# A change to a kernel

A Trainium2 kernel in raw Bass. Each change is traced through the code before it is run; then its result is given, and at the end why.

## The inputs

The reference program's inputs, by name, type and shape:

~~~text
x: float32 [16, 256, 512]
ctx_1024: float32 [16, 256, 512]
g_xattn: float32 [1]
g_ffn: float32 [1]
L0_xattn_Wq: float32 [512, 512]
L0_xattn_Wkv: float32 [512, 1024]
L0_ffn_gate_w: float32 [512, 8]
L0_ffn_gate_b: float32 [8]
L0_ffn_w1: float32 [8, 512, 512]
L0_ffn_b1: float32 [8, 512]
L0_ffn_w2: float32 [8, 512, 512]
L0_ffn_b2: float32 [8, 512]
L0_ffn_w3: float32 [8, 512, 512]
L0_ffn_b3: float32 [8, 512]
~~~

## The kernel

This version passes the check below. Parts that the changes do not touch are left out, as marked.

~~~python
from contextlib import ExitStack
import numpy as np
import concourse.bass as bass
from concourse import mybir
F32 = mybir.dt.float32
F32R = mybir.dt.float32r
I32 = mybir.dt.int32
U32 = mybir.dt.uint32
BF16 = mybir.dt.bfloat16
ALU = mybir.AluOpType
ACT = mybir.ActivationFunctionType
AX_X = mybir.AxisListType.X
P = 128
B, S, D, E = 16, 256, 512, 8
TOK = B * S
TOPK = 2
DC = D // P
RC = S // P
TILE = 352
CHUNKS = [(a, min(P, TILE - a)) for a in range(0, TILE, P)]
TH = len(CHUNKS)
EXPERTS_OWN = (TH * D + DC * D + 3 * DC * TILE) * 4 + 224
TILES_MAX = -(-TOK // TILE)
NT_MIN = -(-TOK * TOPK // TILE)
NT = (TOK * TOPK + E * (TILE - 1)) // TILE
REGION = TILES_MAX * TILE
NSLOT = E * REGION
GLO = 32
EPS = 1e-5
SCALE = 1.0 / float(np.sqrt(D))
def need(eng, sem, value):
    if not isinstance(value, int) or value > 0:
        eng.wait_ge(sem, value)
def exists(m, count):
    return not isinstance(m, int) or 0 <= m < count
def pipeline(eng, body, first, loop_first, loop_end, end):
    assert (loop_end - loop_first) % 2 == 0
    for i in range(first, loop_first):
        body(i, i % 2)
    with eng.Fori(loop_first, loop_end - 1, 2) as i:
        body(i, loop_first % 2)
        body(i + 1, (loop_first + 1) % 2)
    for i in range(loop_end, end):
        body(i, i % 2)
WARM = 14
BATCHES = (-1, 3, 13, B - 1)
AHEAD = 4
QB = 32
NQ = P // QB
BY_BLOCKS = 4
GATE_BLOCKS = 12
# ... lines 52 to 57 stand in the diff
    return not isinstance(m, int) or 0 <= m < GATE_BLOCKS
def late(m):
    return not isinstance(m, int) or 0 <= m < LATE_GATE
def in_time(m):
    return isinstance(m, int) and LATE_GATE <= m < B
def by_pe(m):
    return isinstance(m, int) and GATE_BLOCKS <= m < B
def tile_pipeline(eng, body, tiles):
    with eng.Fori(2, tiles - AHEAD) as j:
        body(j, AHEAD + 1)
    for left in range(AHEAD, 0, -1):
        body(tiles - left, left)
def has_tile(ahead, left):
    return ahead < left
def flamingo_block(nc, x, x_t, ctx_t, g_xattn, g_ffn, wq_t, wk_t, wv, gate_w, gate_b,
                   w1, w2, w3, b1, b2, b3, out, xn2_dram, slot_tok, slot_w):
    x_v = x.rearrange("b (p c) d -> b p c d", p=P)
    out_v = out.rearrange("b (p c) d -> b p c d", p=P)
    xn2_v = xn2_dram.rearrange("(b p c) d -> b p c d", c=RC, p=P)
    slot_pair = nc.dram_tensor("slot_pair", (NSLOT, 2), U32).ap()
    rows_dram = nc.dram_tensor("rows_dram", (TILE, D), F32).ap()
    w_dram = [w1, w2, w3]
    W_IN = [16 * NQ, 16, 16]
    b_dram = [b1, b2, b3]
    with ExitStack() as ctx:
        def sem(name):
            return ctx.enter_context(nc.semaphore(name))
        def alloc(stack, name, shape, dt):
            return stack.enter_context(nc.sbuf_tensor(name, shape, dt))
        ident = alloc(ctx, "ident", [P, P], F32)
        tri = alloc(ctx, "tri", [P, P], F32)
        ident_half = alloc(ctx, "ident_half", [P, P], BF16)
        tri_half = alloc(ctx, "tri_half", [P, P], BF16)
        ones_half = alloc(ctx, "ones_half", [P, P], BF16)
        tg_attn = alloc(ctx, "tg_attn", [P, 1], F32)
        tg_ffn = alloc(ctx, "tg_ffn", [P, 1], F32)
        g_raw = alloc(ctx, "g_raw", [P, 2], F32)
        wq_mean = alloc(ctx, "wq_mean", [P, DC, 2], F32)
        iota_i = alloc(ctx, "iota_i", [P, E], I32)
        ebase_i = alloc(ctx, "ebase_i", [P, E], I32)
        jidx_i = alloc(ctx, "jidx_i", [P, NT], I32)
        thr = alloc(ctx, "thr", [P, TILES_MAX], F32)
        thr_e = alloc(ctx, "thr_e", [P, 2, E, TILES_MAX], F32)
        first_row = alloc(ctx, "first_row", [P, NT], F32)
        iota_e = alloc(ctx, "iota_e", [P, E], F32)
        ebase = alloc(ctx, "ebase", [P, E], F32)
        jidx = alloc(ctx, "jidx", [P, NT], F32)
        tokall = alloc(ctx, "tokall", [P, B * RC], U32)
        base = alloc(ctx, "base", [P, RC, E], F32)
        table = alloc(ctx, "table", [P, NT, 2], I32)
        extra = alloc(ctx, "extra", [P, 1], I32)
        tile_onehot = alloc(ctx, "tile_onehot", [P, E, NT], F32)
# ... lines 110 to 115 stand in the diff
            wq_raw = alloc(tmp, "wq_raw", [P, DC, D], F32)
            wk_raw = alloc(tmp, "wk_raw", [P, DC, D], F32)
            wv_raw = alloc(tmp, "wv_raw", [P, DC, D], F32)
            wq_hi = alloc(tmp, "wq_hi", [P, DC, D], F32R)
            wq_lo = alloc(tmp, "wq_lo", [P, DC, D], F32R)
            wk_hi = alloc(tmp, "wk_hi", [P, DC, D], F32R)
            wk_lo = alloc(tmp, "wk_lo", [P, DC, D], F32R)
        x_all = alloc(ctx, "x_all", [P, B, RC, D], F32)
        with ExitStack() as ph:
            a_hi = alloc(ph, "a_hi", [P, DC, D], F32R)
            a_lo = alloc(ph, "a_lo", [P, DC, D], F32R)
            wv_hi = alloc(ph, "wv_hi", [P, DC, D], F32R)
            wv_lo = alloc(ph, "wv_lo", [P, DC, D], F32R)
            c_raw = alloc(ph, "c_raw", [P, DC, S], F32)
            c_hi = alloc(ph, "c_hi", [P, DC, S], F32R)
            c_lo = alloc(ph, "c_lo", [P, DC, S], F32R)
            qa_hi = alloc(ph, "qa_hi", [P, DC, S], F32R)
            qa_lo = alloc(ph, "qa_lo", [P, DC, S], F32R)
            v_hi = alloc(ph, "v_hi", [P, RC, D], F32R)
            v_lo = alloc(ph, "v_lo", [P, RC, D], F32R)
            pexp = alloc(ph, "pexp", [P, RC, S], F32)
            pt_hi = alloc(ph, "pt_hi", [P, RC, S], F32R)
            pt_lo = alloc(ph, "pt_lo", [P, RC, S], F32R)
            xt_raw = alloc(ph, "xt_raw", [P, DC, S], F32)
            xt_hi = alloc(ph, "xt_hi", [P, DC, S], F32R)
            xt_lo = alloc(ph, "xt_lo", [P, DC, S], F32R)
            zeros = alloc(ph, "zeros", [P, NSLOT // P], F32)
            alloc(ph, "xg_room", [P, TH * D - NSLOT // P], F32)
            gate_rows = alloc(ph, "gate_rows", [P, S // QB, P], F32)
            gt_raw = alloc(ph, "gt_raw", [P, DC, S], F32)
            alloc(ph, "experts_own_room", [P, EXPERTS_OWN // 4 - TH * D - S // QB * P - DC * S], F32)
            gt_hi = alloc(ph, "gt_hi", [P, DC, S], F32R)
            gt_lo = alloc(ph, "gt_lo", [P, DC, S], F32R)
            xn2 = alloc(ph, "xn2", [P, RC, D], F32)
            gw_raw = alloc(ph, "gw_raw", [P, DC, E], F32)
            gw = alloc(ph, "gw", [P, DC, GLO + E], F32R)
            gb = alloc(ph, "gb", [E, 1], F32)
            st1 = alloc(ph, "st1", [P, RC, 6], F32)
            mv1 = alloc(ph, "mv1", [P, RC, 2], F32)
            rn1 = alloc(ph, "rn1", [P, 4, RC], F32)
            st2 = alloc(ph, "st2", [P, RC, 6], F32)
            mv2 = alloc(ph, "mv2", [P, RC, 2], F32)
            rn2 = alloc(ph, "rn2", [P, 4, RC], F32)
            mhalf = alloc(ph, "mhalf", [P, RC], F32)
            smax = alloc(ph, "smax", [P, RC], F32)
            nbias = alloc(ph, "nbias", [P, RC], F32)
            ssum = alloc(ph, "ssum", [P, RC], F32)
            rsum = alloc(ph, "rsum", [P, RC], F32)
            coef = alloc(ph, "coef", [P, RC], F32)
            logit_low = alloc(ph, "logit_low", [E, S], F32)
            logit = alloc(ph, "logit", [E, S], F32)
            gmax = alloc(ph, "gmax", [E, 1], F32)
            gsum = alloc(ph, "gsum", [E, 2], F32)
            probs = alloc(ph, "probs", [E, S], F32)
            top = alloc(ph, "top", [P, RC, E], F32)
            topi = alloc(ph, "topi", [P, RC, E], U32)
            oh = alloc(ph, "oh", [P, RC, TOPK, E], F32)
            ind = alloc(ph, "ind", [P, RC, E], BF16)
            full = alloc(ph, "full", [P, RC, E], F32)
            prod = alloc(ph, "prod", [P, RC, TOPK, E], F32)
            pos = alloc(ph, "pos", [P, RC, TOPK], F32)
            slot_u = alloc(ph, "slot_u", [P, NSEND, RC * TOPK], U32)
            pair = alloc(ph, "pair", [P, NSEND, RC * TOPK, 2], U32)
            ntile = alloc(ph, "ntile", [P, E], F32)
            cum = alloc(ph, "cum", [P, E], F32)
            onesE = alloc(ph, "onesE", [P, E], F32)
            le = alloc(ph, "le", [P, NT, E - 1], F32)
            lep = alloc(ph, "lep", [P, NT, E - 1], F32)
            tile_e = alloc(ph, "tile_e", [P, NT], F32)
            tile_prev = alloc(ph, "tile_prev", [P, NT], F32)
            row1 = alloc(ph, "row1", [P, NT], F32)
            row2 = alloc(ph, "row2", [P, 1], F32)
            before = alloc(ph, "before", [P, E], F32)
            ntile_all = alloc(ph, "ntile_all", [P, E], F32)
            passed = alloc(ph, "passed", [P, E - 1], F32)
        with ExitStack() as ph:
            w_raw = [alloc(ph, f"w_raw{n}", [P, DC, D], F32) for n in range(2)]
            w_hi0 = alloc(ph, "w_hi0", [P, DC, D], F32R)
            w_lo0 = alloc(ph, "w_lo0", [P, DC, D], F32R)
            w_raw.append(alloc(ph, "w_raw2", [P, DC, D], F32))
            w_hi1 = alloc(ph, "w_hi1", [P, DC, D], F32R)
            w_hi2 = alloc(ph, "w_hi2", [P, DC, D], F32R)
            w_lo2 = alloc(ph, "w_lo2", [P, DC, D], F32R)
            wb = alloc(ph, "wb", [P, TILE, 2], F32)
            et_hi = alloc(ph, "et_hi", [P, DC, TILE], F32R)
            et_lo = alloc(ph, "et_lo", [P, DC, TILE], F32R)
            alloc(ph, "xt_rest", [P, (3 * DC * S + RC * S - 2 * TILE - 2 * DC * TILE)], F32)
            xg = alloc(ph, "xg", [P, TH, D], F32)
            w_lo1 = alloc(ph, "w_lo1", [P, DC, D], F32R)
            h = alloc(ph, "h", [P, DC, TILE], F32)
            h_hi0 = alloc(ph, "h_hi0", [P, DC, TILE], F32R)
            h_lo0 = alloc(ph, "h_lo0", [P, DC, TILE], F32R)
            bias = [alloc(ph, f"bias{n}", [P, DC], F32) for n in range(3)]
            idx = alloc(ph, "idx", [P, TH, 2], U32)
            nb3 = alloc(ph, "nb3", [P, DC], F32)
            wsum = alloc(ph, "wsum", [P, 1], F32)
            acc = alloc(ph, "acc", [P, DC], F32)
            h_hi1 = alloc(ph, "h_hi1", [P, DC, TILE], F32R)
            h_lo1 = alloc(ph, "h_lo1", [P, DC, TILE], F32R)
            xq = alloc(ph, "xq", [P, TILE // QB, P], F32)
            et = alloc(ph, "et", [P, DC, TILE], F32)
            h_hi, h_lo = [h_hi0, h_hi1], [h_lo0, h_lo1]
            w_hi, w_lo = [w_hi0, w_hi1, w_hi2], [w_lo0, w_lo1, w_lo2]
        with ExitStack() as ph:
            vs_rest = alloc(ph, "vs_rest", [P, DC, E], F32)
            v3 = alloc(ph, "v3", [P, DC, 3, E], BF16)
            v_rows = alloc(ph, "v_rows", [P, 2, D], F32)
            v24 = alloc(ph, "v24", [3 * E, D], BF16)
            ind24 = alloc(ph, "ind24", [3 * E, TOK], BF16)
        bank = [ctx.enter_context(nc.psum_tensor(f"bank{n}", [P, 512], F32)) for n in range(8)]
        bS = bank[0]
        bQ = [bank[1], bank[2]]
        bV = [bank[3], bank[4]]
        bG = [bank[5], bank[6]]
        bR = bank[7]
        bA = [bank[3], bank[4], bank[5], bank[6]]
        def layer_banks(n, m):
            first = {(0, 0): (0, 1, 2, 6), (0, 1): (4, 5, 6, 0), (1, 0): (0, 1, 2, 3),
                     (2, 0): (4, 5, 6, 0), (1, 1): (1, 2, 3, 7)}
            own = (0, 1, 2, 3) if n == 1 else (4, 5, 6, 7)
            return [bank[b] for b in (first.get((n, m), own) if isinstance(m, int) else own)]
        def row_banks(m):
            first = {0: (1, 2, 0), 1: (4, 5, 3), 2: (1, 2, 3)}
            return [bank[b] for b in (first.get(m, (0, 1, 2)) if isinstance(m, int) else (0, 1, 2))]
        first_qa = [bank[0], bank[1], bank[2], bank[7]]
        def gate_banks(m):
            return [bank[4], bank[5]] if isinstance(m, int) and m == B - 1 else bG
        R_LOGIT = bR[0:E, 0:S]
        R_LOGIT_LOW = bR[GLO:GLO + E, 0:S]
        R_PROB = bR[:, 256:256 + RC * E]
        R_RANK = bR[:, 288:288 + RC * E]
        R_TOT = bR[:, 304:304 + RC * E]
        s_iota = sem("s_iota")
        s_pool_const = sem("s_pool_const")
        s_conv = sem("s_conv")
        s_half = sem("s_half")
        s_zero = sem("s_zero")
        s_zero_dma = sem("s_zero_dma")
        s_small = sem("s_small")
        s_tanh = sem("s_tanh")
        s_wq_in = [sem(f"s_wq_in{n}") for n in range(DC)]
        s_wk_in = [sem(f"s_wk_in{n}") for n in range(DC)]
        s_wv_in = sem("s_wv_in")
        s_wq_hi, s_wk_hi, s_wv_hi, s_gw_hi = sem("s_wq_hi"), sem("s_wk_hi"), sem("s_wv_hi"), sem("s_gw_hi")
        s_wq_lo, s_wk_lo, s_wv_lo, s_gw_lo = sem("s_wq_lo"), sem("s_wk_lo"), sem("s_wv_lo"), sem("s_gw_lo")
        a_mm, a_his, a_los = sem("a_mm"), sem("a_his"), sem("a_los")
        x_in, c_in = sem("x_in"), sem("c_in")
        ln1_stat, ln1_small, xt_in = sem("ln1_stat"), sem("ln1_small"), sem("xt_in")
        s_gw_zero = sem("s_gw_zero")
        s_wq_sum, s_wq_mean = sem("s_wq_sum"), sem("s_wq_mean")
        ln2_stat, ln2_small, xn2_ready = sem("ln2_stat"), sem("ln2_small"), sem("xn2_ready")
        c_his, c_los = sem("c_his"), sem("c_los")
        xt_his, xt_los = sem("xt_his"), sem("xt_los")
        qa_done, qa_his, qa_los = sem("qa_done"), sem("qa_his"), sem("qa_los")
        sc_done, nbias_ready, exp_done = sem("sc_done"), sem("nbias_ready"), sem("exp_done")
        tp_done, pt_his, pt_los = sem("tp_done"), sem("pt_his"), sem("pt_los")
        v_done, v_his, v_los = sem("v_done"), sem("v_his"), sem("v_los")
        pv_done, coef_ready, x2_done, xn2_out = sem("pv_done"), sem("coef_ready"), sem("x2_done"), sem("xn2_out")
        gate_rows_in, gt_ready = sem("gate_rows_in"), sem("gt_ready")
        tg_done, gt_his, gt_los = sem("tg_done"), sem("gt_his"), sem("gt_los")
        gate_done, gmax_ready, gexp_done, probs_ready = sem("gate_done"), sem("gmax_ready"), sem("gexp_done"), sem("probs_ready")
        pt8_done, top_step, rank_done, slot_step = sem("pt8_done"), sem("top_step"), sem("rank_done"), sem("slot_step")
        pair_sent = [sem(f"pair_sent{n}") for n in range(NSEND)]
        v_acc = sem("v_acc")
        early_step, table_step = sem("early_step"), sem("table_step")
        w_in = [sem(f"w_in{n}") for n in range(3)]
        b_in = [sem(f"b_in{n}") for n in range(3)]
        w_his = [sem(f"w_his{n}") for n in range(3)]
        w_los = [sem(f"w_los{n}") for n in range(3)]
        w_first_hi, w_first_lo = sem("w_first_hi"), sem("w_first_lo")
        idx_in, wb_in, gathered = sem("idx_in"), sem("wb_in"), sem("gathered")
        rows_out, xq_in, et_ready = sem("rows_out"), sem("xq_in"), sem("et_ready")
        te_done, et_his, et_los = sem("te_done"), sem("et_his"), sem("et_los")
        l_done = [sem(f"l_done{n}") for n in range(3)]
        relu_done = [sem(f"relu_done{n}") for n in range(2)]
        h_his = [sem(f"h_his{n}") for n in range(2)]
        h_los = [sem(f"h_los{n}") for n in range(2)]
# ... lines 293 to 298 stand in the diff
        o_done, out_sent = sem("o_done"), sem("out_sent")
        res_dve, res_copied, res_pool = sem("res_dve"), sem("res_copied"), sem("res_pool")
        NTOP, NSTEP = 6, 9
        NEARLY, NTAB = 11, 17
        waited = {name: sem(f"waited_{name}") for name in ("sp", "act", "pool", "dve", "pe")}
        def buf(m, parity):
            return m - KNOWN + 1 if isinstance(m, int) and m > KNOWN else parity
        def sends_by_end(n):
            return sum(1 for m in range(B) if buf(m, m % 2) == n)
        PAIRS = B // 2
        turn_banks = [bank[2], bank[3]]
        out_banks = [bank[n] for n in (4, 5, 6, 7, 0, 1)]
        def by_pool(n):
            return n >= 8 and n % 4 == 3
        def pool_rows(n):
            return sum(1 for i in range(n) if by_pool(i))
        def dve_rows(n):
            return n - pool_rows(n)
        def wait_alone(eng, name):
            eng.sem_inc(waited[name], 1)
        def tiles_in_use(eng):
            eng.wait_ge(table_step, NTAB)
            return eng.value_load(extra[0:1, 0:1], min_val=0, max_val=NT - NT_MIN) + NT_MIN
        def by_token(t):
            return t[:].rearrange("p k (q c) -> p k c q", c=RC)
        def by_row(t):
            return t[:].rearrange("p k (c q) -> p k c q", c=RC)
        block = ctx.enter_context(nc.Block())
        @block.sync
        def _(sp):
            for n in range(DC):
                sp.dma_start(wq_raw[:, n], wq_t[:, n]).then_inc(s_wq_in[n], 16)
                sp.dma_start(wk_raw[:, n], wk_t[:, n]).then_inc(s_wk_in[n], 16)
            sp.dma_start(xt_raw[:], x_t[0]).then_inc(xt_in, 16)
            sp.dma_start(c_raw[:], ctx_t[0]).then_inc(c_in, 16)
            sp.dma_start(wv_raw[:], wv).then_inc(s_wv_in, 16)
            sp.dma_start(g_raw[:, 0:1], g_xattn.rearrange("(a n) -> a n", a=1).broadcast_to([P, 1])).then_inc(s_small, 16)
            sp.dma_start(g_raw[:, 1:2], g_ffn.rearrange("(a n) -> a n", a=1).broadcast_to([P, 1])).then_inc(s_small, 16)
            for q in range(NQ):
                sp.dma_start(gw_raw[q * QB:(q + 1) * QB], gate_w[:, q].rearrange("(i k) e -> i k e", k=DC)).then_inc(s_small, 16)
            sp.dma_start(gb[:], gate_b.rearrange("(e n) -> e n", n=1)).then_inc(s_small, 16)
            sp.dma_start(x_all[:, 0], x_v[0]).then_inc(x_in, 16)
            sp.wait_ge(s_zero, 1)
            zero_rows = slot_pair.rearrange("(h p n) a -> h p (n a)", h=2, p=P)
            for n in range(2):
                sp.dma_start(zero_rows[n], zeros[:].bitcast(U32)).then_inc(s_zero_dma, 16)
            def store_xn2(m):
                need(sp, xn2_ready, RC * (m + 1))
                sp.dma_start(xn2_v[bass.ds(m, 1)].rearrange("a p c d -> p a c d"),
                             xn2[:].rearrange("p (a c) d -> p a c d", a=1)).then_inc(xn2_out, 16)
            def load_gate_rows(m):
                need(sp, xn2_out, 16 * (m + 1))
                need(sp, gt_ready, m)
                for q in range(NQ):
                    rows = xn2_dram[bass.ds(m * S, S), q * P:(q + 1) * P].rearrange("(g b) d -> b g d", b=QB)
                    sp.dma_start(gate_rows[q * QB:(q + 1) * QB], rows).then_inc(gate_rows_in, 16)
            def batch(b, parity):
                if exists(b + 1, B) and not (isinstance(b, int) and b + 1 == 0):
                    need(sp, c_los, b + 1)
                    sp.dma_start(c_raw[:], ctx_t[b + 1] if isinstance(b, int) else
                                 ctx_t[bass.ds(b + 1, 1)].rearrange("a p c s -> (a p) c s")).then_inc(c_in, 16)
                if exists(b + 3, B):
                    need(sp, x_in, (b + 3) * 16)
                    if isinstance(b, int) and b + 3 == 2:
                        sp.wait_ge(a_mm, DC)
                        sp.wait_ge(s_wv_lo, 1)
                    sp.dma_start(x_all[:, bass.ds(b + 3, 1)], x_v[bass.ds(b + 3, 1)].rearrange("a p c d -> p a c d")
                                 ).then_inc(x_in, 16)
                if exists(b - 1, B):
                    store_xn2(b - 1)
                if exists(b + 2, B) and not (isinstance(b, int) and b + 2 == 0):
                    need(sp, xt_los, b + 2)
                    sp.dma_start(xt_raw[:], x_t[b + 2] if isinstance(b, int) else
                                 x_t[bass.ds(b + 2, 1)].rearrange("a p c s -> (a p) c s")).then_inc(xt_in, 16)
                if by_dve(b - 1):
                    load_gate_rows(b - 1)
            batch(-2, 0)
            pipeline(sp, batch, *BATCHES)
            def load_w(n, m):
                need(sp, w_los[n], m)
                wait_alone(sp, "sp")
                e = sp.value_load(table[0:1, bass.ds(m, 1), 0:1], min_val=0, max_val=E - 1)
                def load():
                    if n > 0:
                        sp.dma_start(w_raw[n][:], w_dram[n][bass.ds(e, 1)].rearrange("a p c d -> (a p) c d")
                                     ).then_inc(w_in[n], 16)
                    else:
                        for q in range(NQ):
                            rows = w_dram[0][bass.ds(e, 1), :, q].rearrange("a (i k) d -> i (a k) d", k=DC)
                            sp.dma_start(w_raw[0][q * QB:(q + 1) * QB], rows).then_inc(w_in[0], 16)
                if isinstance(m, int) and m == 0:
                    load()
                    return
                previous = sp.value_load(table[0:1, bass.ds(m - 1, 1), 0:1], min_val=0, max_val=E - 1)
                with sp.If(e != previous):
                    load()
                with sp.Else():
                    sp.sem_inc(w_in[n], W_IN[n])
            def load_b(n, m):
                if n < 2:
                    need(sp, relu_done[n], DC * m)
                else:
                    need(sp, part_done, m)
                wait_alone(sp, "sp")
                e = sp.value_load(table[0:1, bass.ds(m, 1), 0:1], min_val=0, max_val=E - 1)
# ... lines 404 to 414 stand in the diff
                r = sp.value_load(table[0:1, bass.ds(m, 1), 1:2], min_val=0, max_val=NSLOT - TILE)
                sp.dma_start(wb[:].rearrange("p n a -> p (n a)").bitcast(U32),
                             slot_pair[bass.ds(r, TILE)].rearrange("(o n) a -> o (n a)", o=1).broadcast_to([P, 2 * TILE])
                             ).then_inc(wb_in, 16)
# ... lines 419 to 444 stand in the diff
                need(sp, xq_in, 16 * NQ * (m - BY_BLOCKS))
                wait_alone(sp, "sp")
                full = TILE // P
                sp.dma_start(rows_dram[0:full * P].rearrange("(c p) d -> p c d", p=P), xg[:, 0:full]).then_inc(rows_out, 16)
                sp.dma_start(rows_dram[full * P:], xg[0:TILE - full * P, full]).then_inc(rows_out, 16)
            def load_quarters(m):
                need(sp, rows_out, 32 * (m - BY_BLOCKS + 1))
                wait_alone(sp, "sp")
                need(sp, et_ready, m - BY_BLOCKS)
                wait_alone(sp, "sp")
                for q in range(NQ):
                    rows = rows_dram[:, q * P:(q + 1) * P].rearrange("(g b) d -> b g d", b=QB)
                    sp.dma_start(xq[q * QB:(q + 1) * QB], rows).then_inc(xq_in, 16)
            def tile(j, left):
                if has_tile(1, left):
                    load_w(2, j + 1)
                    load_b(1, j + 1)
                if has_tile(2, left):
                    load_w(1, j + 2)
                    load_b(0, j + 2)
                by_blocks = not isinstance(j, int) or j + 3 >= BY_BLOCKS
                if has_tile(3, left) and by_blocks:
                    store_rows(j + 3)
                if has_tile(4, left):
                    load_idx(j + 4)
                if has_tile(3, left):
                    if by_blocks:
                        load_quarters(j + 3)
                    load_w(0, j + 3)
                if has_tile(1, left):
                    load_b(2, j + 1)
                    load_wb(j + 1)
            tile(0, AHEAD + 1)
            tile(1, AHEAD + 1)
            tiles = tiles_in_use(sp)
            for n in range(NSEND):
                sp.wait_ge(pair_sent[n], 16 * RC * TOPK * sends_by_end(n))
            tile_pipeline(sp, tile, tiles)
            for b in range(B):
                sp.wait_ge(res_dve, dve_rows(RC * (b + 1)))
                need(sp, res_pool, pool_rows(RC * (b + 1)))
                sp.dma_start(out_v[b], x_all[:, b]).then_inc(out_sent, 16)
            sp.wait_ge(out_sent, 16 * B)
        @block.gpsimd
        def _(pool):
            pool.memset(zeros[:], 0.0).then_inc(s_zero, 1)
            pool.memset(ident[:], 0.0).then_inc(s_iota, 1)
            pool.memset(ones_half[:], 1.0).then_inc(s_pool_const, 1)
            pool.memset(tri[:], 1.0).then_inc(s_iota, 1)
# ... lines 494 to 499 left out
                               pattern=[[1, P]], channel_multiplier=-1).then_inc(s_pool_const, 1)
            pool.iota(iota_i[:], pattern=[[1, E]], base=0, channel_multiplier=0).then_inc(s_iota, 1)
            pool.iota(ebase_i[:], pattern=[[REGION, E]], base=0, channel_multiplier=0).then_inc(s_iota, 1)
            pool.iota(jidx_i[:], pattern=[[1, NT]], base=0, channel_multiplier=0).then_inc(s_iota, 1)
            pool.iota(tokall[:].rearrange("p (b c) -> p b c", c=RC), pattern=[[S, B], [1, RC]], base=0, channel_multiplier=RC).then_inc(s_iota, 1)
            pool.wait_ge(s_pool_const, 5)
            def inverse_deviation(mv, rn, done, m):
                wait_alone(pool, "pool")
                pool.tensor_scalar(rn[:, 0, :], mv[:, :, 1], EPS, None, ALU.add).then_inc(done, 1)
                pool.wait_ge(done, 4 * m + 1)
                pool.tensor_tensor(rn[:, 1, :], rn[:, 0, :], mhalf[:], ALU.pow).then_inc(done, 1)
                pool.wait_ge(done, 4 * m + 2)
                wait_alone(pool, "pool")
            def norm1_scale(m):
                need(pool, ln1_stat, RC * (m + 1))
                need(pool, exp_done, RC * m)
                inverse_deviation(mv1, rn1, ln1_small, m)
                pool.tensor_scalar(rn1[:, 2, :], rn1[:, 1, :], SCALE, None, ALU.mult).then_inc(ln1_small, 1)
                pool.tensor_scalar(rn1[:, 3, :], rn1[:, 1, :], -SCALE, None, ALU.mult).then_inc(ln1_small, 1)
            def norm2_scale(m):
                need(pool, ln2_stat, RC * (m + 1))
                need(pool, xn2_ready, RC * m)
                inverse_deviation(mv2, rn2, ln2_small, m)
                pool.tensor_scalar(rn2[:, 2, :], mv2[:, :, 0], -1.0, None, ALU.mult).then_inc(ln2_small, 1)
                pool.wait_ge(ln2_small, 4 * m + 3)
                pool.tensor_tensor(rn2[:, 3, :], rn2[:, 2, :], rn2[:, 1, :], ALU.mult).then_inc(ln2_small, 1)
            def context_low(m):
                need(pool, c_his, m + 1)
                pool.tensor_tensor(c_lo[:], c_raw[:], c_hi[:].bitcast(F32), ALU.subtract).then_inc(c_los, 1)
            def send_pairs(m, parity):
                k = buf(m, parity)
                need(pool, slot_step, NSTEP * (m + 1))
                if isinstance(m, int) and m == 0:
                    pool.wait_ge(s_zero_dma, 32)
                wait_alone(pool, "pool")
                for n in range(RC * TOPK):
                    pool.indirect_dma_start(slot_pair, bass.IndirectOffsetOnAxis(ap=slot_u[:, k, n:n + 1], axis=0),
                                            pair[:, k, n], None).then_inc(pair_sent[k], 16)
            def batch(b, parity):
                if isinstance(b, int) and b == BATCHES[0]:
                    context_low(0)
                    norm1_scale(0)
                elif exists(b + 1, B):
                    norm1_scale(b + 1)
                    context_low(b + 1)
                if isinstance(b, int) and b == KNOWN + 2:
                    gather(0)
                if exists(b - 2, B):
                    send_pairs(b - 2, parity)
# ... lines 549 to 555 stand in the diff
                    need(pool, te_done, TH * m)
                else:
                    need(pool, rows_out, 32 * (m - BY_BLOCKS))
                wait_alone(pool, "pool")
# ... lines 560 to 566 stand in the diff
                    pool.wait_ge(gate_done, B)
                    pool.wait_ge(xn2_out, 16 * B)
                for k in range(2):
                    pool.wait_ge(h_his[n], 2 * m + k + 1)
                    pool.tensor_tensor(h_lo[n][:, 2 * k:2 * k + 2], h[:, 2 * k:2 * k + 2],
                                       h_hi[n][:, 2 * k:2 * k + 2].bitcast(F32), ALU.subtract).then_inc(h_los[n], 1)
            for n in range(DC):
                pool.wait_ge(s_wk_hi, n + 1)
                pool.tensor_tensor(wk_lo[:, n], wk_raw[:, n], wk_hi[:, n].bitcast(F32), ALU.subtract
                                   ).then_inc(s_wk_lo, 1)
            pipeline(pool, batch, *BATCHES)
            gather(1)
            send_pairs(B - 3, (B - 3) % 2)
            norm2_scale(B - 1)
            gather(2)
            send_pairs(B - 2, (B - 2) % 2)
            h_low(1, 0)
            h_low(0, 1)
            gather(3)
            send_pairs(B - 1, (B - 1) % 2)
            h_low(1, 1)
            h_low(0, 2)
            gather(4)
            def tile(j, left):
                if has_tile(3, left):
                    gather(j + 3)
            tiles = tiles_in_use(pool)
            pool.wait_ge(xn2_out, 16 * B)
            tile_pipeline(pool, tile, tiles)
            for n in filter(by_pool, range(B * RC)):
                pool.wait_ge(res_copied, pool_rows(n + 1))
                row = x_all[:, n // RC, n % RC]
                pool.tensor_tensor(row, v_rows[:, (n // 4) % 2], row, ALU.add).then_inc(res_pool, 1)
        @block.scalar
        def _(act):
            def exp(m):
                need(act, nbias_ready, 2 * (m + 1))
                need(act, tp_done, m)
                for c in range(RC):
                    act.activation(pexp[:, c], bS[:, c * S:(c + 1) * S], ACT.Exp, bias=nbias[:, c:c + 1],
                                   scale=rn1[:, 2, c:c + 1], accum_out=ssum[:, c:c + 1]).then_inc(exp_done, 1)
            def xt_high(m):
                act.wait_ge(xt_in, 16 * (m + 1))
                need(act, qa_done, 2 * m)
                act.activation(by_row(xt_hi), by_token(xt_raw), ACT.Copy).then_inc(xt_his, 1)
            def v_high(m):
                need(act, pv_done, 2 * m)
                for k in range(RC):
                    need(act, v_done, 2 * m + k + 1)
# ... lines 616 to 653 left out
            def norm2(m):
# ... lines 655 to 658 left out
                for c in range(RC):
                    act.activation(xn2[:, c], x_all[:, bass.ds(m, 1), c].rearrange("p a d -> p (a d)"),
# ... lines 661 to 736 left out
            def et_high(m, chunks=range(TH)):
                need(act, l_done[0], 2 * m)
                if not isinstance(m, int):
                    act.wait_ge(et_ready, m - BY_BLOCKS + 1)
                    act.activation(et_hi[:], et[:], ACT.Copy).then_inc(et_his, TH)
                    return
                for c in chunks:
                    a, n = CHUNKS[c]
                    act.wait_ge(te_done, TH * m + c + 1)
# ... lines 746 to 754 left out
            et_high(0, range(2, TH))
# ... lines 756 to 802 left out
        def _(dve):
# ... lines 804 to 822 left out
            def stats(src_batch, st, mv, done, step_sem_base):
                wait_alone(dve, "dve")
                for c in range(RC):
                    dve.bn_stats(st[:, c], x_all[:, bass.ds(src_batch, 1), c].rearrange("p a d -> p (a d)")
# ... lines 827 to 829 left out
                for c in range(RC):
                    dve.bn_aggr(mv[:, c], st[:, c]).then_inc(done, 1)
            def low(dst, src, hi, done):
                dve.tensor_tensor(dst, src, hi.bitcast(F32), ALU.subtract).then_inc(done, 1)
# ... lines 834 to 868 left out
            def slots(m, parity):
                k = buf(m, parity)
                dve.wait_ge(rank_done, m + 1)
                dve.tensor_copy(ind_all[:, bass.ds(m, 1)].rearrange("p a c r e -> p (a c) r e"),
# ... lines 873 to 888 left out
                dve.tensor_copy(both[:, :, :, 0], tokall[:, bass.ds(m * RC, RC)].unsqueeze(2).broadcast_to([P, RC, TOPK])
# ... lines 890 to 915 left out
            def attended(m):
# ... lines 917 to 921 left out
                for c in range(RC):
                    row = x_all[:, bass.ds(m, 1), c].rearrange("p a d -> p (a d)")
# ... lines 924 to 986 left out
            def link(ins, done, step):
                step[0] += 1
                ins.then_inc(done, 1)
                dve.wait_ge(done, step[0])
            def tile_list(do, first, n, passed):
# ... lines 992 to 994 left out
                do(dve.tensor_reduce(tile_e[:, first:first + n], le[:, 0:n], AX_X, ALU.add))
# ... lines 996 to 1005 left out
            def write_table(do, first, n):
                rows = slice(first, first + n)
                do(dve.scalar_tensor_tensor(out=table[:, rows, 1], in0=tile_e[:, rows], scalar=float(REGION),
                                            in1=row1[:, 0:n], op0=ALU.mult, op1=ALU.add))
                do(dve.tensor_copy(table[:, rows, 0], tile_e[:, rows]))
                do(dve.tensor_tensor(tile_onehot[:, :, rows], tile_e[:, rows].unsqueeze(1).broadcast_to([P, E, n]),
# ... lines 1012 to 1066 left out
            def transpose_blocks(m):
                dve.wait_ge(xq_in, 16 * NQ * (m - BY_BLOCKS + 1))
                need(dve, et_his, TH * m)
                dve.transpose(et[:].rearrange("p k (g b) -> p g k b", b=QB),
                              xq[:].rearrange("p g (i k) -> p g k i", k=DC)).then_inc(et_ready, 1)
            def et_low(m, chunks=range(TH)):
                if not isinstance(m, int):
                    dve.wait_ge(et_his, TH * (m + 1))
                    dve.tensor_tensor(et_lo[:], et[:], et_hi[:].bitcast(F32), ALU.subtract).then_inc(et_los, TH)
                    return
                for c in chunks:
                    a, n = CHUNKS[c]
                    dve.wait_ge(et_his, TH * m + c + 1)
# ... lines 1080 to 1090 left out
            def weighted_sum(m, last=False):
# ... lines 1092 to 1106 left out
                dve.tensor_tensor(v_add[:], part[:].unsqueeze(1).broadcast_to([P, E, DC]),
                                  tile_onehot[:, :, bass.ds(m, 1)].broadcast_to([P, E, DC]), ALU.mult
# ... lines 1109 to 1119 left out
            et_low(0, range(2, TH))
# ... lines 1121 to 1183 left out
        def _(pe):
            def split_product(out_ap, left, right, done=None):
# ... lines 1186 to 1191 left out
                if done is not None:
                    last.then_inc(done, 1)
# ... lines 1194 to 1196 left out
            def transpose_rows(src, banks, done):
                for dc in range(DC):
# ... lines 1199 to 1201 left out
                    if dc % 2 == 1:
                        last.then_inc(done, 1)
# ... lines 1204 to 1207 left out
            for c in range(DC):
# ... lines 1209 to 1214 left out
                for n in range(DC):
                    rows = slice(n * P, (n + 1) * P)
                    pe.matmul(bA[n][:], wq_hi[:, c, rows], wk_lo[:, c], start=False, stop=False)
                    last = pe.matmul(bA[n][:], wq_lo[:, c, rows], wk_hi[:, c], start=False, stop=(c == DC - 1))
# ... lines 1219 to 1256 left out
            def xn2_transposes(m):
                need(pe, xn2_ready, RC * (m + 1))
                need(pe, gt_los, 2 * m)
                if isinstance(m, int) and m == B - 1:
                    need(pe, et_los, TH + 2)
                transpose_rows(xn2, gate_banks(m), tg_done)
            def x_times_a(m, between=None):
                need(pe, xt_los, m + 1)
                if isinstance(m, int) and m == 0:
                    for c in range(DC):
                        pe.wait_ge(a_los, c + 1)
                        for n in range(DC):
                            rows = slice(n * P, (n + 1) * P)
                            out = first_qa[n][:, 0:S]
                            pe.matmul(out, a_hi[:, c, rows], xt_hi[:, c], start=(c == 0), stop=False)
                            pe.matmul(out, a_hi[:, c, rows], xt_lo[:, c], start=False, stop=False)
                            last = pe.matmul(out, a_lo[:, c, rows], xt_hi[:, c], start=False, stop=(c == DC - 1))
# ... lines 1274 to 1300 left out
            def gate_transposes(m):
                need(pe, probs_ready, m + 1)
                wait_alone(pe, "pe")
                for c in range(RC):
                    rows = slice(c, None, RC) if by_dve(m) else slice(c * P, (c + 1) * P)
                    last = pe.transpose(R_PROB[:, c * E:(c + 1) * E], probs[:, rows], ident[0:E, 0:E])
# ... lines 1307 to 1347 left out
            def layer1_first():
                need(pe, et_los, TH)
                for k in range(2):
                    pe.wait_ge(w_first_lo if k == 0 else w_los[0], 1)
                    for oc in range(2):
                        z = layer_banks(0, 0)[oc][:, 0:TILE]
                        rows = slice(oc * P, (oc + 1) * P)
                        for i in range(2 * k, 2 * k + 2):
                            pe.matmul(z, w_hi[0][:, i, rows], et_hi[:, i], start=(i == 0), stop=False)
                            pe.matmul(z, w_hi[0][:, i, rows], et_lo[:, i], start=False, stop=False)
                            last = pe.matmul(z, w_lo[0][:, i, rows], et_hi[:, i], start=False, stop=(i == DC - 1))
                last.then_inc(l_done[0], 1)
            def layer1_half(m, k):
                need(pe, w_los[0], m + 1)
                need(pe, et_los, TH * (m + 1))
# ... lines 1363 to 1372 left out
            def layer2_first():
                for k in range(2):
                    pe.wait_ge(w_first_lo if k == 0 else w_los[1], 2 - k)
                    need(pe, h_los[0], k + 1)
                    for oc in range(2):
                        z = layer_banks(1, 0)[oc][:, 0:TILE]
                        rows = slice(oc * P, (oc + 1) * P)
                        for i in range(2 * k, 2 * k + 2):
                            pe.matmul(z, w_hi[1][:, i, rows], h_hi[0][:, i], start=(i == 0), stop=False)
                            pe.matmul(z, w_hi[1][:, i, rows], h_lo[0][:, i], start=False, stop=False)
                            last = pe.matmul(z, w_lo[1][:, i, rows], h_hi[0][:, i], start=False, stop=(i == DC - 1))
                last.then_inc(l_done[1], 1)
            def layer2_half(m, k, left=AHEAD + 1):
                need(pe, w_los[1], m + 1)
                need(pe, h_los[0], 2 * (m + 1))
                if isinstance(m, int):
                    need(pe, et_los, TH * (m + 2))
# ... lines 1390 to 1400 left out
            def layer3_by_parts(m):
                need(pe, w_los[2], m + 1)
                need(pe, part_done, m)
                for k in range(2):
                    need(pe, h_los[1], 2 * m + k + 1)
                    for oc in range(DC):
                        z = layer_banks(2, m)[oc][:, 0:TILE]
                        rows = slice(oc * P, (oc + 1) * P)
                        for i in range(2 * k, 2 * k + 2):
                            pe.matmul(z, w_hi[2][:, i, rows], h_hi[1][:, i], start=(i == 0), stop=False)
                            pe.matmul(z, w_hi[2][:, i, rows], h_lo[1][:, i], start=False, stop=False)
                            last = pe.matmul(z, w_lo[2][:, i, rows], h_hi[1][:, i], start=False, stop=(i == DC - 1))
                        if k == 1:
                            last.then_inc(last_done, 1)
            def row_transposes(m, chunks=range(TH)):
                need(pe, gathered, 16 * TH * (m + 1))
# ... lines 1417 to 1472 left out
            pe.wait_ge(et_los, TH * BY_BLOCKS)
            tile_pipeline(pe, tile, tiles_in_use(pe))
            def turn_indicators(k):
                if k >= 2:
                    pe.wait_ge(ind24_done, k - 1)
                for i in range(2 * RC):
                    rows = ind_all[:, 2 * k + i // RC, i % RC].rearrange("p r e -> p (r e)")
                    out = turn_banks[k % 2][0:3 * E, i * P:(i + 1) * P]
                    last = pe.matmul(out, rows, ident_half[:], start=True, stop=True)
# ... lines 1482 to 1506 left out
def kernel(x, ctx_1024, g_xattn, g_ffn, L0_xattn_Wq, L0_xattn_Wkv, L0_ffn_gate_w, L0_ffn_gate_b,
# ... lines 1508 to 1532 left out
    xn2_dram = nc.dram_tensor("xn2_dram", (TOK, D), F32).ap()
    slot_tok = nc.dram_tensor("slot_tok", (NSLOT, 1), U32).ap()
# ... lines 1535 to 1538 left out
~~~

## The check

Each version is built for the chip and then run in the instruction-level simulator with its race detector on. The run must end, and the outputs must be finite and agree with the reference within bounds. A version can fail by a data race, a semaphore race, a deadlock, NaN or inf, wrong values, a read of memory that it has not written, or a refusal by the build. The simulator fills memory that was never written with NaN and refuses most reads of bytes that still belong to an earlier tile.

## Change 1, to the kernel above

~~~diff
--- before.py
+++ after.py
@@ -52,6 +52,7 @@
 LATE_GATE = GATE_BLOCKS + 1
 KNOWN = B - 4
 EARLY = 8
+IDX_EARLY = 4
 NSEND = 2 + B - KNOWN - 1
 assert EARLY <= (KNOWN * S * TOPK - E * (TILE - 1)) // TILE and EARLY >= AHEAD + 2
 def by_dve(m):
@@ -110,6 +111,7 @@
         part = alloc(ctx, "part", [P, DC], F32)
         v_add = alloc(ctx, "v_add", [P, E, DC], F32)
         v_sum = alloc(ctx, "v_sum", [P, E, DC], F32)
+        first_idx = [alloc(ctx, f"first_idx{n}", [P, TH, 2], U32) for n in range(IDX_EARLY)]
         ind_all = alloc(ctx, "ind_all", [P, B, RC, 3, E], BF16)
         with ExitStack() as tmp:
             alloc(tmp, "x_head_room", [P, 2 * RC * D], F32)
@@ -293,6 +295,7 @@
         bn_step, gate_step = sem("bn_step"), sem("gate_step")
         gate_low_done = sem("gate_low_done")
         tail_small, wsum_step, part_done = sem("tail_small"), sem("wsum_step"), sem("part_done")
+        first_idx_in = [sem(f"first_idx_in{n}") for n in range(IDX_EARLY)]
         v_step, vt_done, v24_ready = sem("v_step"), sem("vt_done"), sem("v24_ready")
         last_done = sem("last_done")
         turned, ind24_done = sem("turned"), sem("ind24_done")
@@ -404,11 +407,16 @@
                 sp.dma_start(bias[n][:], b_dram[n][bass.ds(e, 1)].rearrange("a p c -> (a p) c")
                              ).then_inc(b_in[n], 16)
             def load_idx(m):
-                need(sp, gathered, 16 * TH * m)
-                wait_alone(sp, "sp")
+                if isinstance(m, int) and m < IDX_EARLY:
+                    into, done = first_idx[m], first_idx_in[m]
+                else:
+                    into, done = idx, idx_in
+                    if not (isinstance(m, int) and m == IDX_EARLY):
+                        need(sp, gathered, 16 * TH * m)
+                        wait_alone(sp, "sp")
                 r = sp.value_load(table[0:1, bass.ds(m, 1), 1:2], min_val=0, max_val=NSLOT - TILE)
                 for c, (first, rows) in enumerate(CHUNKS):
-                    sp.dma_start(idx[0:rows, c], slot_pair[bass.ds(r + first, rows)]).then_inc(idx_in, 16)
+                    sp.dma_start(into[0:rows, c], slot_pair[bass.ds(r + first, rows)]).then_inc(done, 16)
             def load_wb(m):
                 need(sp, part_done, m)
                 wait_alone(sp, "sp")
@@ -419,26 +427,24 @@
             sp.wait_ge(early_step, NEARLY)
             for n in range(2):
                 sp.wait_ge(pair_sent[n], 16 * RC * TOPK * KNOWN // 2)
-            load_idx(0)
+            for m in range(IDX_EARLY):
+                load_idx(m)
             sp.wait_ge(qa_done, 2 * B)
             load_w(0, 0)
             load_w(1, 0)
             for n in range(3):
                 load_b(n, 0)
-            load_idx(1)
             store_xn2(B - 2)
             sp.wait_ge(c_los, B)
             sp.wait_ge(v_done, RC * B)
             load_w(2, 0)
             load_w(0, 1)
-            load_idx(2)
             store_xn2(B - 1)
             sp.wait_ge(pv_done, RC * B)
             load_wb(0)
             load_w(1, 1)
             load_b(0, 1)
             load_w(0, 2)
-            load_idx(3)
             def store_rows(m):
                 need(sp, gathered, 16 * TH * (m + 1))
                 wait_alone(sp, "sp")
@@ -549,7 +555,12 @@
                 if exists(b, B):
                     norm2_scale(b)
             def gather(m):
-                need(pool, idx_in, 16 * TH * (m + 1))
+                if isinstance(m, int) and m < IDX_EARLY:
+                    rows_of = first_idx[m]
+                    pool.wait_ge(first_idx_in[m], 16 * TH)
+                else:
+                    rows_of = idx
+                    need(pool, idx_in, 16 * TH * (m - IDX_EARLY + 1))
                 if isinstance(m, int) and m == 0:
                     pool.wait_ge(xn2_ready, RC * KNOWN + 1)
                 if isinstance(m, int) and m <= BY_BLOCKS:
@@ -560,7 +571,7 @@
                 rows = xn2_dram[0:KNOWN * S] if isinstance(m, int) and m < EARLY else xn2_dram
                 for c, (_, n) in enumerate(CHUNKS):
                     pool.indirect_dma_start(xg[0:n, c], None, rows,
-                                            bass.IndirectOffsetOnAxis(ap=idx[0:n, c, 0:1], axis=0)
+                                            bass.IndirectOffsetOnAxis(ap=rows_of[0:n, c, 0:1], axis=0)
                                             ).then_inc(gathered, 16)
             def h_low(n, m):
                 if n == 1 and isinstance(m, int) and m == 0:
~~~

### Trace

1. Hunks in order.
 - `IDX_EARLY = 4` is added.
 - Four SBUF tensors `first_idx0..3`, `[P, TH, 2]` U32, are allocated in the kernel-wide stack before `ind_all`.
 - Four semaphores `first_idx_in0..3` are added.
 - `load_idx(m)`: for m = 0..3 it fills `first_idx[m]` and raises `first_idx_in[m]` with no wait; for m = 4 it fills `idx` with no wait; from 5 on it keeps the `gathered` wait.
 - The SP prologue issues `load_idx(0..3)` together; the calls for 1, 2 and 3 leave their later places.
 - `gather(m)`: it waits on the matching semaphore, with `idx_in` now counted from tile 4.
 - The gather offsets come from `rows_of`.

2. Constants. TILE = 352 gives chunks (0,128), (128,128), (256,96), so TH = 3. KNOWN = 12, EARLY = 8, NSEND = 5, NT = 31. Each `first_idx` is 24 bytes per partition. EXPERTS_OWN reserves 224 bytes for seven small tensors (three `bias`, `idx`, `nb3`, `wsum`, `acc`), which fits 32 bytes each, so growth is 128 bytes.

3. Does the growth break space or the overlays? Kernel-wide tensors sum to about 6400 bytes, `x_all` is 65536, and the attention phase is about 130750, so about 202700 plus padding. The Trainium skill gives about 208 KiB usable, 212992 bytes, leaving several KiB beyond 5. The phases all start after `x_all` and `tmp` starts where `x_all` does, so everything moves by the same amount. Relative overlays are unchanged. Semaphores number near 140 of the 256 on the core, of which some are reserved.

4. Who writes each index tensor before it is read? `load_idx(0)` issues three DMAs into `first_idx[0][0:rows, c]`, 16 each, total 48. `gather(0)` waits `16 * TH` = 48 and reads `rows_of[0:n, c, 0:1]` with the same row counts 128, 128, 96. Tiles 1 to 3 match on their own tensors and semaphores. Only three DMAs ever raise each one, and the wait takes the full sum, which is the completion the Trainium skill requires of DMA semaphores.

5. Trip 4: `load_idx(4)` in `tile(0)` writes `idx` with no wait. Could an earlier reader exist? Gathers 0 to 3 read `first_idx`, so none does. Could `idx` lie over live attention bytes? With 32-byte slots it starts at phase offset 111104 + 96 = 111200. `experts_own_room` spans 94208 to 111328, and nothing there is used by attention. `gather(4)` needs idx_in 48*(4-4+1) = 48. Closed.

6. Trip 5: `tile(1)` waits gathered 16*3*5 = 240, so gathers 0 to 4 are complete before `idx` is overwritten; `gather(5)` needs 96. In the loop, m is symbolic, so both functions take the `idx` branch: load m waits 48*m, gather m waits 48*(m-3). Load number m-4 on `idx` brings exactly 48*(m-3). The last trips use `tiles - left`, also symbolic, and keep this count. Increments of load m+1 cannot come before gather m finishes, so no `idx_in` wait has mixed sources.

7. The removed SP waits once made `gather(1)` follow the completion of `gather(0)`. Can gathers now overlap on `xg`? `need(pool, te_done, TH * m)` remains for m ≤ 4: `gather(1)` needs 3, and `row_transposes(0)` on PE begins with `need(pe, gathered, 48)`. So te_done 3 implies that gather 0 landed and was read. The same holds at 6, 9 and 12. For m = 5, rows_out 32 comes after `store_rows(4)`, which waits gathered 240. This also keeps PE's waits on `gathered` clear of later increments: gather m+1 starts only after PE passed its wait for m.

8. Are the table rows and slot pairs ready when tiles 1 to 3 are loaded earlier? `early_step` ≥ NEARLY and both `pair_sent` waits at 16*4*6 = 384 precede them all. The assertion gives (6144 - 2808)//352 = 9 ≥ 8 tiles filled by the first 12 batches, so rows of tiles 0 to 3 are complete. Batch 12 also raises `pair_sent[0]` (buf is its parity), but at b = 14 `gather(0)` precedes `send_pairs(12)`, and it needs `first_idx_in[0]`, raised after SP's wait. No mixed increments there.

9. Can `send_pairs(12..15)` write slots being read by loads 1 to 3? Their slots lie beyond the full early tiles, since positions grow with the batch. The old loads 2 and 3 were not held before batch 13's send either. Distinct DRAM rows close it.

10. `wait_alone` no longer stands before `value_load` in `load_idx(0)`. Does that matter? The waits still precede the load on the same SP queue; `tiles_in_use` has the form `wait_ge` then `value_load`. For loads 1 to 4 the neighbour before is a DMA start.

11. What did the moved calls give the SP statements after them? `load_idx(1)` held `store_xn2(B - 2)` behind gathered 48. That store writes rows of batch 14, and early gathers are sliced to `xn2_dram[0:KNOWN * S]`, so they are disjoint. `load_w(2, 0)` keeps its c_los and v_done waits, `load_wb(0)` keeps pv_done, and `load_w(0, 2)` keeps w_los.

12. What did they give Pool and PE? Through SP, gather 2 used to follow the v_done wait, and gather 3 the v_done, pv_done and relu waits. `h_low(1, 0)`, which covers old `gt_lo` and `xn2`, has its own gate_done and xn2_out waits. `xg` lies over `zeros` and its room, already taken by `gather(0)`. PE's transposes for tiles 2 and 3 use banks whose guards stand partly in omitted lines 1417 to 1472, so those are not settled; the printed `layer2_half` has et_los waits.

13. Hang? SP's prologue has fewer waits than before. `gather(4)` needs te_done 12 and idx_in from `tile(0)`; `load_idx(4)` no longer waits on Pool. `tile(1)` waits gathered 240 from `gather(4)`, which depends on nothing later on SP. No cycle appears.

14. Forecast: no printed line leads to a fault. The riskiest new access is the unguarded `load_idx(4)` write to `idx`, closed because gathers 0 to 3 read `first_idx` alone and load 5 waits for 240. Overlap on `xg` is closed by te_done. The remaining doubt is an indirect ordering in the omitted PE lines. The version is expected to pass.

Verdict before the run: it passes the check (chance of passing: 88 in 100).

### Result

The version passed the check. It also gave the right result on a Trainium2 chip.

## Why change 1 passed

A near version failed with a data race:

~~~text
RaceCondition: Single-core race (core 0)
WRITE(first_idx3) without proper synchronization with prior op READ(gt_hi) which is PE instruction #1879, but this WRITE is only synchronized with PE instructions through #1854. The current op is SDMA packets on HWDGE queue of SP (qSPDynamicHW) engines 0,1,2,3,4,5,6,7,8,9,10,11,12,13,14,15 (#137 on engine 0).
Prior Instruction I-5699 :  PE Matmult wait:S[slot_step]>=103 out=[dt.float32@bank7_set:[[512, 40], [1, 256]]] in=[dt.float32r@gt_hi_set:[[1024, 128], [1, 256]], dt.float32r@gw_set:[[160, 128], [1, 40]]] start_tensor_calc=True stop_tensor_calc=False tile_size=(128, 64) tile_position=(0, 0) 
[cut]
~~~

From that version to this one:

~~~diff
--- before.py
+++ after.py
@@ -112,4 +112,5 @@
         v_add = alloc(ctx, "v_add", [P, E, DC], F32)
         v_sum = alloc(ctx, "v_sum", [P, E, DC], F32)
+        first_idx = [alloc(ctx, f"first_idx{n}", [P, TH, 2], U32) for n in range(IDX_EARLY)]
         ind_all = alloc(ctx, "ind_all", [P, B, RC, 3, E], BF16)
         with ExitStack() as tmp:
@@ -209,5 +210,4 @@
             bias = [alloc(ph, f"bias{n}", [P, DC], F32) for n in range(3)]
             idx = alloc(ph, "idx", [P, TH, 2], U32)
-            first_idx = [alloc(ph, f"first_idx{n}", [P, TH, 2], U32) for n in range(IDX_EARLY)]
             nb3 = alloc(ph, "nb3", [P, DC], F32)
             wsum = alloc(ph, "wsum", [P, 1], F32)
~~~

The place most easily broken was where the four index tensors live. SP issues `load_idx(0..3)` while late attention batches still run, so their bytes must belong to no attention tensor that is still read. The alloc before `ind_all` gives them bytes of their own in the kernel-wide stack. `x_all` and all phases shift together by 128 bytes, so the overlays stay as they were.

The near version allocated them after `idx` in the experts phase. `EXPERTS_OWN` ends in `+ 224`, room for seven 32-byte slots. At phase offsets, `idx` is at 111200 and `first_idx0` to `first_idx2` at 111232, 111264 and 111296. `first_idx3` then falls at 111328, exactly where `experts_own_room` ends and `gt_hi` begins. The message names that pair: SP's DMA WRITE to `first_idx3` against PE matmul I-5699 READ of `gt_hi`, with PE ordered only through #1854 while the read is #1879. SP's waits on `early_step` and `pair_sent` do not cover that gate product.

The rule comes from the code (layout) and the message. The counts in `idx_in` and `first_idx_in` hold as printed. The near version on the chip: not run.

The trace in hindsight. The forecast was right. Steps 2 and 3 decide it: 224 bytes hold seven small tensors, and "Relative overlays are unchanged".

Step 3 is false where it says "so about 202700": the experts phase is the larger one, 133856 bytes with padding. With 65536 for `x_all` and 6688 kernel-wide, the total is 206080, leaving about 6,700 under about 212,800. The build still fits.

Step 14 called the `load_idx(4)` write the riskiest; the near version shows the placement was riskier.

Step 12 left the PE bank guards open, and step 7 rests on `te_done` increments that are not printed. The pass settles both for the simulator, and the correct chip result shows no harm there.

To carry over. When a DMA into a new tensor is issued before an overlaid phase has ended, add up the byte offset of that tensor against the hand-counted room of the other phase, and find which live tensor begins where the room ends.
